# A change to a kernel

A Trainium2 kernel in Tile for eight cores. Each change is traced through the code before it is run; then its result is given, and at the end why.

## The inputs

From the reference program:

~~~python
kernel_name = 'mk_rec_standalone_d1_rec_eca47e'
def setup_float32(seed: int = 0):
    np.random.seed(seed)
    _w = jnp.asarray
    def _rec_inputs():
        import jax
        import jax.numpy as jnp
        _rk = jax.random.key(0)
        r_x = -0.000520686 + 1.00062 * jax.random.normal(jax.random.fold_in(_rk, 1), (4096, 32, 16), jnp.float32)
        return r_x
    r_x = _rec_inputs()
    def _L0_rec_setup():
        import jax, jax.numpy as jnp
        import numpy as np
        EPS = 1e-05
        ROWS, FIELDS, EMB = (4096, 32, 16)
        def _batchnorm(h, gamma, beta):
            mean = jnp.mean(h, axis=(0, 2), keepdims=True)
            var = jnp.var(h, axis=(0, 2), keepdims=True)
            return (h - mean) * jax.lax.rsqrt(var + EPS) * gamma[None, :, None] + beta[None, :, None]
        def _cin_layer(out, x, W, b, gamma, beta):
            r, _, e = x.shape
            h = jnp.einsum('rne,rfe->rnfe', out, x).reshape(r, -1, e)
            h = jnp.einsum('rce,oc->roe', h, W) + b[None, :, None]
            return _batchnorm(h, gamma, beta)
        key = jax.random.key(0)
        k = jax.random.split(key, 5)
        x = jax.random.normal(k[0], (ROWS, FIELDS, EMB), dtype=jnp.float32)
        W1 = jax.random.normal(k[1], (128, 1024), dtype=jnp.float32) * (1.0 / np.sqrt(1024))
        b1 = jax.random.normal(k[2], (128,), dtype=jnp.float32) * 0.01
        W2 = jax.random.normal(k[3], (128, 2048), dtype=jnp.float32) * (1.0 / np.sqrt(2048))
        b2 = jax.random.normal(k[4], (128,), dtype=jnp.float32) * 0.01
        g1 = jnp.ones((128,), jnp.float32)
        beta1 = jnp.zeros((128,), jnp.float32)
        g2 = jnp.ones((128,), jnp.float32)
        beta2 = jnp.zeros((128,), jnp.float32)
        return {'x': x, 'W1': W1, 'b1': b1, 'g1': g1, 'beta1': beta1, 'W2': W2, 'b2': b2, 'g2': g2, 'beta2': beta2}
    _L0_rec_all = _L0_rec_setup()
    _L0_rec_in = {k: v for k, v in _L0_rec_all.items() if k in ('W1', 'b1', 'g1', 'beta1', 'W2', 'b2', 'g2', 'beta2', )}
    del _L0_rec_all
    return {
        "r_x": r_x,
        "L0_rec_W1": _L0_rec_in["W1"],
        "L0_rec_b1": _L0_rec_in["b1"],
        "L0_rec_g1": _L0_rec_in["g1"],
        "L0_rec_beta1": _L0_rec_in["beta1"],
        "L0_rec_W2": _L0_rec_in["W2"],
        "L0_rec_b2": _L0_rec_in["b2"],
        "L0_rec_g2": _L0_rec_in["g2"],
        "L0_rec_beta2": _L0_rec_in["beta2"],
    }
def setup_inputs():
    return {k: jnp.asarray(v).astype(jnp.bfloat16) for k, v in setup_float32(0).items()}
~~~

## The kernel

This version passes the check below.

~~~python
from concourse import mybir
import concourse.bass as bass
MARKS = (0, 1, 2, 3, 8, 12, 16)
GROUPS = [(0, 1, 3), (0, 4, 3), (1, 4, 3), (2, 4, 3), (4, 5, 1), (3, 4, 3)]
POOL_GROUP = 5
ALL = [list(range(8))]
EPS = 1e-5
NTOK = 65536.0
def input_shard_spec():
    return {"r_x": (("core_a", "core_b", "hbm"), None, None)}
def kernel(tc, ins, outs):
    nc = tc.nc
    bf, f32 = mybir.dt.bfloat16, mybir.dt.float32
    A = mybir.ActivationFunctionType
    O = mybir.AluOpType
    X = mybir.AxisListType.X
    E = mybir.EngineType
    x, out = ins["r_x"], outs[0]
    diffs = set([0])
    for i, j, n in GROUPS:
        for k in range(n):
            d = (MARKS[j + k] - MARKS[i]) % 32
            diffs.add(min(d, 32 - d))
    assert diffs == set(range(17))
    with (
        tc.sbuf_pool(name="cst", bufs=1) as cp,
        tc.sbuf_pool(name="wrk", bufs=1) as wp,
        tc.tile_pool(name="dr", bufs=1, space=bass.MemoryType.DRAM) as dp,
        tc.psum_pool(name="ps", bufs=1) as pp,
        tc.manual_schedule(engines={E.PE, E.DVE, E.Activation, E.Pool, E.SP}),
    ):
        early = tc.sbuf_pool(name="early", bufs=1)
        ep = early.__enter__()
        cnt = [0]
        def psum(shape, dtype, bank):
            cnt[0] += 1
            return pp.tile(shape, dtype, name=f"ps{cnt[0]}", offset=2048 * bank)
        def p1_tile():
            return ep.tile([128, 3, 512], bf, name="p1", tag="p1", bufs=7)
        def psq_tile():
            return ep.tile([128, 1, 512], bf, name="psq", tag="psq", bufs=2)
        spare = {"p1": [p1_tile()], "psq": [psq_tile()]}
        wz = ep.tile([128, 512], bf, name="wz")
        nc.vector.memset(wz[:], 0.0)
        def keep_warm(n, bank):
            pz = psum([128, 512], f32, bank)
            for _ in range(n):
                nc.tensor.matmul(pz[:], lhsT=wz[:, 0:128], rhs=wz[:], start=True, stop=True)
        xs = ep.tile([128, 4, 32, 16], bf, name="xs")
        xv = x.rearrange("(p a) f e -> p a (f e)", a=4)
        w1 = ep.tile([128, 1024], bf, name="w1")
        w2 = ep.tile([128, 2048], bf, name="w2")
        nc.sync.dma_start(out=xs[:, 0].rearrange("p f e -> p (f e)"), in_=xv[:, 0])
        nc.scalar.dma_start(out=xs[:, 1].rearrange("p f e -> p (f e)"), in_=xv[:, 1])
        nc.scalar.dma_start(out=w1[:], in_=ins["L0_rec_W1"][:, :])
        nc.scalar.dma_start(out=w2[:], in_=ins["L0_rec_W2"][:, :])
        nc.sync.dma_start(out=xs[:, 2:4].rearrange("p a f e -> p a (f e)"), in_=xv[:, 2:4])
        warm = cp.tile([128, 1], f32, name="warm")
        nc.vector.memset(warm[:], 1.0)
        nc.scalar.activation(out=warm[:], in_=warm[:], func=A.Sqrt)
        ident = cp.tile([128, 128], bf, name="ident")
        nc.gpsimd.memset(ident[:], 1.0)
        nc.gpsimd.affine_select(out=ident[:], in_=ident[:], compare_op=O.is_equal, fill=0.0, base=0,
                                pattern=[[-1, 128]], channel_multiplier=1)
        perm = ep.tile([128, 6, 4, 32], bf, name="perm")
        idq = ident[:].rearrange("p (q f) -> p q f", q=4)
        for n_, m in enumerate(MARKS[1:]):
            nc.vector.tensor_copy(out=perm[:, n_, :, 0 : 32 - m], in_=idq[:, :, m:32])
            nc.vector.tensor_copy(out=perm[:, n_, :, 32 - m : 32], in_=idq[:, :, 0:m])
        gb_raw = cp.tile([128, 4], bf, name="gb_raw")
        e16 = cp.tile([64, 128], f32, name="e16")
        nc.gpsimd.memset(e16[:], 0.0)
        for i in range(4):
            nc.gpsimd.affine_select(out=e16[:], in_=e16[:], compare_op=O.not_equal, fill=1.0, base=-16 * i,
                                    pattern=[[-1, 16], [0, 8]], channel_multiplier=1)
        mask4 = cp.tile([64, 4], f32, name="mask4")
        nc.gpsimd.memset(mask4[:], 1.0)
        nc.gpsimd.affine_select(out=mask4[:], in_=mask4[:], compare_op=O.is_ge, fill=0.0, base=0,
                                pattern=[[-16, 4]], channel_multiplier=1)
        nc.gpsimd.affine_select(out=mask4[:], in_=mask4[:], compare_op=O.is_ge, fill=0.0, base=15,
                                pattern=[[16, 4]], channel_multiplier=-1)
        m1 = cp.tile([8, 128], bf, name="m1")
        nc.gpsimd.memset(m1[:], 1.0)
        nc.gpsimd.affine_select(out=m1[:], in_=m1[:], compare_op=O.is_equal, fill=0.0, base=0,
                                pattern=[[0, 16], [1, 8]], channel_multiplier=-1)
        m2 = cp.tile([8, 4, 8, 4], bf, name="m2")
        nc.gpsimd.memset(m2[:], 0.0)
        for j in range(4):
            nc.gpsimd.memset(m2[:, j, :, j], -1.0 / NTOK)
        nc.gpsimd.affine_select(out=m2[:], in_=m2[:], compare_op=O.is_equal, fill=0.0, base=0,
                                pattern=[[0, 4], [1, 8], [0, 4]], channel_multiplier=-1)
        we = ep.tile([128, 48, 48], bf, name="we")
        w1v = w1[:].rearrange("o (u v) -> o u v", u=32)
        def wdiag(u0, v0):
            return bass.AP(we.tensor, 48 * u0 + v0, [list(we.ap[0]), [49, 32]])
        wslot, pairs = {}, [None] * 17
        n0 = 1
        for g, (i, j, n) in enumerate(GROUPS):
            for k in range(n):
                half = (MARKS[j + k] - MARKS[i]) % 32 == 16
                wslot[g, k] = 16 if half else n0
                pairs[wslot[g, k]] = (MARKS[i], MARKS[j + k])
                n0 += not half
        pairs[0] = (0, 0)
        wsum = ep.tile([128, 16, 32], bf, name="wsum")
        def weight_sums(g, eng):
            i, j, n = GROUPS[g]
            n -= (g, n - 1) in wslot and wslot[g, n - 1] == 16
            u, v, dv = MARKS[i], MARKS[j], MARKS[j + 1] - MARKS[j] if n > 1 else 1
            a, b = wdiag(u, v), wdiag(v, u)
            a = bass.AP(a.tensor, a.offset, [a.ap[0], [dv, n], [49, 32]])
            b = bass.AP(b.tensor, b.offset, [b.ap[0], [48 * dv, n], [49, 32]])
            eng.tensor_tensor(out=wsum[:, wslot[g, 0] : wslot[g, 0] + n], in0=a, in1=b, op=O.add)
        rt = [ep.tile([128, 6, 512], bf, name=f"rt{a}") for a in range(4)]
        xt = cp.tile([128, 4, 512], bf, name="xt")
        w1t = ep.tile([128, 17, 128], bf, name="w1t")
        def xpose(dst, a):
            for k in range(4):
                for q in range(4):
                    nc.tensor.transpose(dst[32 * q : 32 * q + 32, 128 * k : 128 * k + 128], xs[:, a, :, 4 * k + q], ident[:])
        def rotmm(a, n, bank):
            t = psum([128, 512], f32, bank)
            nc.tensor.matmul(t[:], lhsT=perm[:, n].rearrange("p q f -> p (q f)"), rhs=xt[:, a], start=True, stop=True)
            return rt[a][:, n], t[:]
        xd1 = [None] + [dp.tile([4, 64, 512], bf, name=f"xd1_{a}") for a in range(1, 4)]
        xd2 = [dp.tile([32, 4, 512], bf, name=f"xd2_{a}") for a in range(4)]
        def spread(a):
            for h in range(2):
                nc.sync.dma_start(out=xd1[a][:, 32 * h : 32 * h + 32], in_=xt[:, a])
        def rotate(a):
            nc.sync.dma_start(out=rt[a][:, 0:3], in_=bass.AP(xd1[a].tensor, 512, [[64 * 512, 4], [512, 32], [1, 1536]]))
            for m in (4, 5, 6):
                nc.sync.dma_start(out=rt[a][:, m - 1], in_=xd1[a][:, MARKS[m] : MARKS[m] + 32])
        def write2(a):
            if a < 3:
                nc.sync.dma_start(out=xd2[a][:].rearrange("f q t -> q f t"), in_=xt[:, a])
                return
            for g in range(2):
                nc.sync.dma_start(out=xd2[a][:].rearrange("f q t -> f (q t)").rearrange("f (g q t) -> g q f t", g=2, q=4)[g],
                                  in_=xt[:, a, 256 * g : 256 * g + 256])
        psq0 = ep.tile([128, 1, 512], bf, name="psq0")
        keep_warm(5, 5)
        px = [psum([128, 1024], bf, b) for b in (7, 6)]
        xpose(px[0][:, 0:512], 0)
        nc.vector.tensor_copy(out=xt[:, 0], in_=px[0][:, 0:512])
        xpose(px[1][:, 0:512], 1)
        nc.vector.tensor_copy(out=xt[:, 1], in_=px[1][:, 0:512])
        spread(1)
        nc.vector.tensor_copy(out=we[:, 0:32, 0:32], in_=w1v)
        rots = [rotmm(0, n, n) for n in range(4)]
        for n in range(3):
            nc.scalar.copy(out=rots[n][0], in_=rots[n][1])
        nc.vector.tensor_copy(out=we[:, 0:32, 32:48], in_=we[:, 0:32, 0:16])
        nc.vector.tensor_copy(out=we[:, 32:48], in_=we[:, 0:16])
        for g in range(6):
            weight_sums(g, nc.vector if g < 2 else nc.gpsimd)
        xpose(px[1][:, 512:1024], 2)
        nc.vector.tensor_copy(out=xt[:, 2], in_=px[1][:, 512:1024])
        spread(2)
        rotate(1)
        rotate(2)
        rots.append(rotmm(0, 4, 0))
        rots.append(rotmm(0, 5, 1))
        nc.scalar.copy(out=rots[3][0], in_=rots[3][1])
        nc.vector.tensor_copy(out=rots[5][0], in_=rots[5][1])
        nc.scalar.copy(out=rots[4][0], in_=rots[4][1])
        def rest_of_x():
            xpose(px[0][:, 512:1024], 3)
            nc.scalar.copy(out=xt[:, 3], in_=px[0][:, 512:1024])
            spread(3)
            write2(0)
            for k, nm in enumerate(("g1", "beta1", "g2", "beta2")):
                nc.sync.dma_start(out=gb_raw[:, k : k + 1], in_=ins["L0_rec_" + nm][:].unsqueeze(1))
            rotate(3)
        def xsrc(a, j):
            s = xd2[a][:].rearrange("(f j) q t -> j f q t", j=4)[j]
            return s.rearrange("f q t -> f (q t)").unsqueeze(0).to_broadcast([16, 8, 2048])
        def weights(b):
            pw = psum([128, 4, 128], bf, (4, 5, 4, 5)[b])
            for d in range(4 * b, 4 * b + 4):
                for q in range(4):
                    nc.tensor.transpose(pw[32 * q : 32 * q + 32, d % 4], wsum[:, d] if d else wdiag(0, 0), ident[:])
            nc.scalar.copy(out=w1t[:, 4 * b : 4 * b + 4], in_=pw[:])
        def weights16():
            pw = psum([128, 128], bf, 6)
            for q in range(4):
                nc.tensor.transpose(pw[32 * q : 32 * q + 32], wdiag(*pairs[16]), ident[:])
            nc.scalar.copy(out=w1t[:, 16], in_=pw[:])
        weights(0)
        nc.scalar.activation(out=psq0[:, 0], in_=xt[:, 0], func=A.Square)
        psel = psum([128, 512], f32, 6)
        for j in range(4):
            nc.tensor.matmul(psel[:, 128 * j : 128 * j + 128], lhsT=m1[:], start=True, stop=True,
                             rhs=m2[:, j].rearrange("b f j -> b (f j)").unsqueeze(1).to_broadcast([8, 4, 32]))
        sel = cp.tile([128, 4, 128], bf, name="sel")
        nc.scalar.copy(out=sel[:].rearrange("p j f -> p (j f)"), in_=psel[:])
        stp = [[cp.tile([128, (13, 16)[l]], f32, name=f"stp{l}{k}") for k in range(2)] for l in range(2)]
        st0 = cp.tile([128, 3, 2], f32, name="st0")
        st1 = cp.tile([128, 2, 2], f32, name="st1")
        nc.gpsimd.memset(st0[:], 0.0)
        sdt = [cp.tile([128, 6], f32, name=f"sdt{k}") for k in range(2)]
        for l in range(2):
            nc.gpsimd.memset(stp[l][0][:], 0.0)
            nc.gpsimd.memset(stp[l][1][:], 0.0)
            nc.gpsimd.memset(stp[l][1][:, (12, 15)[l] : (13, 16)[l]], EPS / 8.0)
            nc.gpsimd.memset(sdt[l][:], 0.0)
        nc.gpsimd.memset(sdt[1][64:128, 4:5], EPS / 8.0)
        dup = cp.tile([128, 64], bf, name="dup")
        gb = cp.tile([128, 4], f32, name="gb")
        bn = cp.tile([128, 2], f32, name="bn")
        b16 = cp.tile([128, 2], f32, name="b16")
        bm = cp.tile([64, 4], f32, name="bm")
        def pool_consts():
            nc.gpsimd.tensor_tensor(out=dup[:], in0=ident[:, 0:64], in1=ident[:, 64:128], op=O.add)
            nc.gpsimd.tensor_copy(out=gb[:], in_=gb_raw[:])
            for l in range(2):
                nc.gpsimd.tensor_scalar(out=bn[:, l : l + 1], in0=gb[:, 2 * l + 1 : 2 * l + 2], scalar1=NTOK, scalar2=None, op0=O.mult)
            for l in range(2):
                nc.gpsimd.tensor_scalar(out=b16[:, l : l + 1], in0=gb[:, 2 * l + 1 : 2 * l + 2], scalar1=16.0, scalar2=None, op0=O.mult)
            nc.gpsimd.tensor_scalar(out=bm[:], in0=mask4[:], scalar1=bn[0:64, 0:1], scalar2=None, op0=O.mult)
        zs = {}
        def newz(l, a):
            zs[l, a] = wp.tile([128, 2048], bf, name="z", tag="z", bufs=6)
            return zs[l, a]
        def esum(z, dst, lo, n=2048):
            t = wp.tile([128, 1024], bf, name="tree", tag="tree", bufs=1)
            nc.vector.tensor_tensor(out=t[lo:, 0 : n // 2], in0=z[lo:, 0 : n // 2], in1=z[lo:, n // 2 : n], op=O.add)
            while n > 512:
                n //= 2
                nc.vector.tensor_tensor(out=t[lo:, 0 : n // 2], in0=t[lo:, 0 : n // 2], in1=t[lo:, n // 2 : n], op=O.add)
            nc.vector.tensor_tensor(out=dst, in0=t[lo:, 0:128], in1=t[lo:, 128:256], op=O.add)
        def src(a, m, n):
            return rt[a][:, m - 1 : m - 1 + n] if m else xt[:, a : a + 1]
        def sq(a):
            p = spare["psq"].pop() if spare["psq"] else psq_tile()
            nc.scalar.activation(out=p[:, 0], in_=src(a, 0, 1)[:, 0], func=A.Square)
            return p
        def prod(a, g):
            i, j, n = GROUPS[g]
            eng = nc.gpsimd if g == POOL_GROUP or g == 4 and a in (1, 2) else nc.vector
            p = spare["p1"].pop() if spare["p1"] else p1_tile()
            in0 = src(a, i, 1)
            eng.tensor_tensor(out=p[:, 0:n], in0=in0.to_broadcast([128, n, 512]) if n > 1 else in0,
                              in1=src(a, j, n), op=O.mult)
            return p
        def l1mm(acc, p, d, k, first, last, half=None):
            for q in range(4):
                s = slice(32 * q, 32 * q + 32)
                if half is None:
                    nc.tensor.matmul(acc[q], lhsT=w1t[s, d, :], rhs=p[s, k, :], start=first, stop=last)
                    continue
                for g in range(2):
                    nc.tensor.matmul(acc[q][64 * g : 64 * g + 64, 256 * half : 256 * half + 256],
                                     lhsT=w1t[s, d, 64 * half : 64 * half + 64], rhs=p[s, k, 256 * g : 256 * g + 256],
                                     start=first, stop=last)
        def bank_sum(t, z, dst):
            nc.vector.tensor_scalar(out=z, in0=t, scalar1=1.0, scalar2=0.0, op0=O.mult, op1=O.add, accum_out=dst)
        def bank_id(t, z, dst):
            nc.scalar.activation(out=z, in_=t, func=A.Identity, accum_out=dst)
        def bank_sq(t, dst):
            n = t.shape[1]
            junk = cp.tile([128, 1024], bf, name="junk", tag="junk", bufs=1)
            nc.scalar.activation(out=junk[:, 0:n], in_=t, func=A.Square, scale=1.0 / 256.0, accum_out=dst)
        hx, xx = {}, {}
        def load_x(a, j):
            xx[a, j] = wp.tile([128, 2048], bf, name="xx", tag="xx", bufs=8)
            nc.sync.dma_start(out=xx[a, j][:], in_=xsrc(a, j))
        def load_h(a, i):
            hx[a, i] = wp.tile([128, 2048], bf, name="hx", tag="hx", bufs=8)
            if a < 3:
                nc.sync.dma_start(out=hx[a, i][:],
                                  in_=zs[0, a][16 * i : 16 * i + 16, :].unsqueeze(1).to_broadcast([16, 8, 2048]))
                return
            for g in range(2):
                nc.sync.dma_start(out=hx[a, i][:, 1024 * g : 1024 * g + 1024],
                                  in_=zs[0, a][64 * g + 16 * i : 64 * g + 16 * i + 16, 0:1024].unsqueeze(1).to_broadcast([16, 8, 1024]))
        def load_xh(a, part=slice(0, 8)):
            for f, n in (((load_x, 0), (load_h, 0), (load_x, 1), (load_x, 2), (load_x, 3),
                          (load_h, 1), (load_h, 2), (load_h, 3))[part]):
                f(a, n)
        sqs = {0: psq0}
        for a in range(4):
            bank = 4 * (a % 2)
            if a < 2:
                acc = [psum([128, 1024], f32, bank + 2 * h) for h in range(2)]
                accq = [acc[q // 2][:, 512 * (q % 2) : 512 * (q % 2) + 512] for q in range(4)]
            else:
                accq = [psum([128, 512], f32, bank + q)[:] for q in range(4)]
            if a == 3:
                sta0 = cp.tile([128, 2, 8, 6], f32, name="sta0")
                cm0 = tc.collective(replica_groups=ALL, shared_outs=[sta0[:]], sems=1)
                cc0 = cm0.__enter__()
            ps = {0: prod(a, 0)}
            ps[POOL_GROUP] = prod(a, POOL_GROUP)
            for g in range(1, 5):
                ps[g] = prod(a, g)
            if a in (1, 2):
                t, zp, b = pending
                if b == 0:
                    bank_sum(t[:], zp[:, 1024:2048], stp[0][0][:, 2:3])
                else:
                    bank_sum(t[:, 512:1024], zp[:, 1536:2048], stp[0][0][:, 8:9])
                    bank_id(t[:, 0:512], zp[:, 1024:1536], stp[0][0][:, 3:4])
                bank_sq(t[:], stp[0][1][:, 2 + b : 3 + b])
            half = 0 if a == 3 else None
            l1mm(accq, sqs[a], 0, 0, True, False, half)
            if a == 0:
                weights(1)
                weights16()
            for g in range(6):
                for k in range(GROUPS[g][2]):
                    l1mm(accq, ps[g], wslot[g, k], k, False, g == 5 and k == 2, half)
                if (a, g) == (0, 0):
                    weights(2)
                    weights(3)
                if (a, g) == (0, 1):
                    rest_of_x()
            if a == 3:
                pool_consts()
            for b in {0: (1, 2), 1: (3,)}.get(a, ()):
                sqs[b] = sq(b)
            if a < 3:
                z = newz(0, a)
            if a < 2:
                bank_id(acc[0][:], z[:, 0:1024], stp[0][0][:, a : a + 1])
                bank_sq(acc[0][:], stp[0][1][:, a : a + 1])
                pending = (acc[1], z, a)
            elif a == 2:
                acc2 = accq
        acc3, ps3 = accq, ps
        load_xh(0, slice(0, 5))
        early.__exit__(None, None, None)
        late = tc.tile_pool(name="late", bufs=1, reuse_waits="tile")
        lp = late.__enter__()
        rcv1 = lp.tile([128, 8, 256], bf, name="rcv1")
        rA = lp.tile([128, 8, 384], bf, name="rA")
        rB = lp.tile([128, 8, 128], bf, name="rB")
        ot = lp.tile([128, 8, 4, 192], bf, name="ot")
        P2 = {}
        def prod2(a, c):
            P2[a, c] = lp.tile([128, 2048], bf, name="p2", tag="p2", bufs=16)
            eng = nc.gpsimd if c in ((2, 6, 10, 14), (3, 7, 11, 15), (3, 7, 11, 15), (3, 7, 11))[a] else nc.vector
            eng.tensor_tensor(out=P2[a, c][:], in0=hx[a, c // 4][:], in1=xx[a, c % 4][:], op=O.mult)
        w2v = w2[:].rearrange("o (i p j) -> o i j p", i=4, j=4)
        z2, z3 = zs[0, 2], newz(0, 3)
        s2c = lambda k, q: stp[0][k][:, 4 + q : 5 + q]
        for q in range(4):
            (bank_sum if q else bank_id)(acc2[q], z2[:, 512 * q : 512 * q + 512], s2c(0, q))
            bank_sq(acc2[q], s2c(1, q))
        pw2 = psum([128, 4, 4, 128], bf, 0)
        for i in range(4):
            for j in range(4):
                nc.tensor.transpose(pw2[:, i, j], w2v[:, i, j], ident[:])
        raw = cp.tile([128, 4, 64], f32, name="raw")
        pr = psum([128, 3, 64], f32, 2)
        def row_sums(b):
            for e in range(16):
                nc.tensor.matmul(pr[:, b], lhsT=zs[0, b][:, 128 * e : 128 * e + 128], rhs=ident[:, 64:128], start=e == 0, stop=e == 15)
        row_sums(0)
        row_sums(1)
        for q in range(4):
            t = acc3[q][:, 0:256]
            bank_sum(t, z3[:, 256 * q : 256 * q + 256], stp[0][0][:, 9 + q : 10 + q])
            if q != 1:
                bank_sq(t, st0[:, 2, 1:2] if q == 3 else stp[0][1][:, 8 + q : 9 + q])
        junk2 = cp.tile([128, 256], bf, name="junk2")
        nc.vector.scalar_tensor_tensor(out=junk2[:], in0=z3[:, 256:512], scalar=1.0 / 65536.0, in1=z3[:, 256:512], op0=O.mult, op1=O.mult,
                                       accum_out=st0[:, 1, 1:2])
        l1mm(acc3, sqs[3], 0, 0, True, False, 1)
        for g in range(6):
            for k in range(GROUPS[g][2]):
                l1mm(acc3, ps3[g], wslot[g, k], k, False, g == 5 and k == 2, 1)
        w2t = cp.tile([128, 4, 4, 128], bf, name="w2t")
        nc.scalar.copy(out=w2t[:].rearrange("p i j o -> p (i j o)"), in_=pw2[:].rearrange("p i j o -> p (i j o)"))
        def gather(dst, *parts):
            with tc.collective(replica_groups=ALL, shared_outs=[dst[:]], sems=1) as cc:
                (recv,) = cc.sems
                n = 0
                for o, i in parts:
                    n += cc.remote_dma_broadcast_einops(o, i, remote_sem=recv, repeat="R p f -> S p R f")
                cc.wait_inc(recv, n, acquire=[dst[:]])
        staD = cp.tile([128, 2, 8, 2], f32, name="staD")
        cmd = []
        def stats_out():
            for k in range(2):
                nc.vector.tensor_reduce(out=st0[0:64, 0, k : k + 1], in_=stp[0][k][0:64], op=O.add, axis=X)
                nc.vector.tensor_reduce(out=st0[64:128, 0, k : k + 1], in_=stp[0][k][64:128, 9 - k : 13 - k], op=O.add, axis=X)
            n = 0
            for h in range(2):
                n += cc0.remote_dma_broadcast_einops(sta0[0:64, h], st0[64 * h : 64 * h + 64].rearrange("p t k -> p (t k)"),
                                                     remote_sem=cc0.sems[0], repeat="R p f -> S p R f")
            cc0.wait_inc(cc0.sems[0], n, acquire=[sta0[:]])
            cm0.__exit__(None, None, None)
            cmd.append(tc.collective(replica_groups=ALL, shared_outs=[staD[:]], sems=1))
            cmd.append(cmd[0].__enter__())
            return sta0[:].rearrange("p h r (t k) -> p k (h r t)", k=2)
        def stats_in(nm, sta, p):
            tot = cp.tile([128, 2], f32, name=f"tot{nm}")
            nc.vector.tensor_reduce(out=tot[p], in_=sta[p], op=O.add, axis=X)
            v = cp.tile([128, 3], f32, name=f"v{nm}")
            nc.vector.scalar_tensor_tensor(out=v[p, 0:1], in0=tot[p, 0:1], scalar=1.0 / NTOK / NTOK, in1=tot[p, 0:1],
                                           op0=O.mult, op1=O.mult)
            nc.vector.tensor_scalar(out=v[p, 0:1], in0=tot[p, 1:2], scalar1=v[p, 0:1], scalar2=EPS,
                                    op0=O.subtract, op1=O.max)
            nc.scalar.activation(out=v[p, 0:1], in_=v[p, 0:1], func=A.Sqrt)
            if nm == "d":
                nc.vector.tensor_scalar(out=v[p, 2:3], in0=tot[p, 0:1], scalar1=-16.0 / NTOK, scalar2=None, op0=O.mult)
            elif nm == "2":
                nc.vector.tensor_scalar(out=v[p, 2:3], in0=tot[p, 0:1], scalar1=-16.0 / NTOK, scalar2=gb[:, 2:3], op0=O.mult, op1=O.mult)
            nc.vector.reciprocal(out=v[p, 1:2], in_=v[p, 0:1])
            return tot if nm == "h" else v[p, 2:3], v[p, 1:2]
        def affine(nm, mean, rstd, gam, bet16, p=slice(0, 128)):
            ab = cp.tile([128, 2], f32, name=f"ab{nm}")
            nc.vector.tensor_scalar(out=ab[p, 0:1], in0=rstd, scalar1=gam, scalar2=None, op0=O.mult)
            nc.vector.scalar_tensor_tensor(out=ab[p, 1:2], in0=mean, scalar=ab[p, 0:1], in1=bet16,
                                           op0=O.mult, op1=O.add)
            return ab
        for c in range(2):
            P2[0, c] = lp.tile([128, 2048], bf, name="p2", tag="p2", bufs=16)
        def part(eng, c, lo, hi):
            eng.tensor_tensor(out=P2[0, c][:, lo:hi], in0=hx[0, 0][:, lo:hi], in1=xx[0, c][:, lo:hi], op=O.mult)
        part(nc.gpsimd, 0, 0, 1536)
        sta = stats_out()
        part(nc.vector, 0, 1536, 2048)
        part(nc.vector, 1, 0, 1024)
        prod2(0, 2)
        tot, rstd = stats_in("h", sta, slice(0, 64))
        gate = dp.tile([64, 96], f32, name="gate")
        nc.sync.dma_start(out=gate[:], in_=sta0[0:64].rearrange("p h r f -> p (h r f)"))
        load_xh(0, slice(5, 8))
        for a in range(1, 4):
            write2(a)
        load_xh(1)
        sn4 = cp.tile([64, 2, 4], f32, name="sn4")
        nc.vector.tensor_scalar(out=sn4[:, 0], in0=mask4[:], scalar1=rstd, scalar2=gb[0:64, 0:1], op0=O.mult, op1=O.mult)
        pe_ = psum([128, 8], f32, 3)
        nc.tensor.matmul(pe_[:, 0:4], lhsT=e16[:], rhs=sn4[:, 0], start=True, stop=True)
        nc.vector.scalar_tensor_tensor(out=sn4[:, 1], in0=sn4[:, 0], scalar=tot[0:64, 0:1], in1=bm[:], op0=O.mult, op1=O.subtract)
        pe2 = psum([128, 8], f32, 1)
        nc.tensor.matmul(pe2[:, 0:4], lhsT=e16[:], rhs=sn4[:, 1], start=True, stop=True)
        sc = cp.tile([128, 2, 4], f32, name="sc")
        w2s = cp.tile([128, 4, 4, 128], bf, name="w2s")
        w2n = cp.tile([128, 4, 4, 128], bf, name="w2n")
        nc.vector.tensor_scalar(out=w2s[:, 0], in0=w2t[:, 0], scalar1=pe_[:, 0:1], scalar2=None, op0=O.mult)
        nc.scalar.copy(out=sc[:, 0], in_=pe_[:, 0:4])
        nc.scalar.copy(out=sc[:, 1], in_=pe2[:, 0:4])
        row_sums(2)
        for i in range(1, 4):
            nc.scalar.activation(out=w2s[:, i], in_=w2t[:, i], func=A.Copy, scale=sc[:, 0, i : i + 1])
            if i == 1:
                nc.scalar.copy(out=raw[:, 0:3], in_=pr[:])
        for i in range(4):
            nc.scalar.activation(out=w2n[:, i], in_=w2t[:, i], func=A.Copy, scale=sc[:, 1, i : i + 1])
        load_xh(2)
        load_xh(3)
        for q in range(4):
            bank_id(acc3[q][:, 256:512], z3[:, 1024 + 256 * q : 1280 + 256 * q], sdt[0][:, q : q + 1])
            bank_sq(acc3[q][:, 256:512], sdt[1][:, q : q + 1])
        part(nc.vector, 1, 1024, 2048)
        for c in range(3, 16):
            prod2(0, c)
            if c == 11:
                nc.vector.tensor_tensor(out=w2n[:, 0:2], in0=w2n[:, 0:2], in1=w2n[:, 2:4], op=O.add)
                nc.vector.tensor_tensor(out=w2n[:, 0], in0=w2n[:, 0], in1=w2n[:, 1], op=O.add)
        vt = cp.tile([128, 128], bf, name="vt")
        vt3 = cp.tile([128, 128], bf, name="vt3")
        nc.gpsimd.memset(vt3[:], 0.0)
        ones = cp.tile([128, 128], f32, name="ones")
        nc.gpsimd.memset(ones[:], 1.0)
        dg = cp.tile([128, 2, 64], f32, name="dg")
        nc.gpsimd.memset(dg[:], 0.0)
        d2a = cp.tile([128, 384], bf, name="d2a")
        d2b = cp.tile([128, 128], bf, name="d2b")
        def linear(accq, a, start, stop):
            for q in range(4):
                s = slice(32 * q, 32 * q + 32)
                nc.tensor.matmul(accq[q], lhsT=vt[s, :], rhs=xt[s, a, :], start=start, stop=stop)
        def chunk(accq, a, c, q, start, stop):
            nc.tensor.matmul(accq[q], lhsT=w2s[:, c // 4, c % 4, :],
                             rhs=P2[a, c][:, 512 * q : 512 * q + 512], start=start, stop=stop)
        def evac2(acc, a):
            z = newz(1, a)
            nc.scalar.activation(out=z[:], in_=acc[:], func=A.Identity, accum_out=stp[1][0][:, 3 + a : 4 + a])
            nc.scalar.activation(out=acc[:], in_=acc[:], func=A.Square, scale=1.0 / 256.0,
                                 accum_out=stp[1][1][:, 3 + a : 4 + a])
        acc = [psum([128, 512], f32, q) for q in range(4)]
        accq = [t[:] for t in acc]
        for c, q in ((0, 0), (0, 1), (0, 3), (1, 0), (1, 1), (0, 2), (1, 3), (1, 2)):
            chunk(accq, 0, c, q, c == 0, False)
        for c in range(2, 16):
            for q in range(4):
                chunk(accq, 0, c, q, False, False)
            if c == 12:
                pv = psum([128, 128], f32, 4)
                for k in range(4):
                    nc.tensor.matmul(pv[:], lhsT=sel[:, k, :], rhs=w2n[:, 0, k, :], start=k == 0, stop=k == 3)
                nc.scalar.copy(out=vt[:], in_=pv[:])
                nc.scalar.copy(out=vt3[96:128], in_=pv[96:128])
                pr = psum([128, 64], f32, 5)
                for e in range(8):
                    nc.tensor.matmul(pr[:], lhsT=z3[:, 1024 + 128 * e : 1152 + 128 * e], rhs=dup[:], start=e == 0, stop=e == 7)
                nc.scalar.copy(out=raw[:, 3], in_=pr[:])
        linear(accq, 0, False, True)
        z = newz(1, 0)
        for q in range(4):
            bank_id(accq[q], z[:, 512 * q : 512 * q + 512], stp[1][0][:, q : q + 1])
            bank_sq(accq[q], stp[1][1][:, q : q + 1])
        std = cp.tile([128, 2], f32, name="std")
        for k in range(2):
            nc.vector.tensor_reduce(out=sdt[k][64:128, 5:6], in_=stp[0][k][64:128, 0 : 9 - k], op=O.add, axis=X)
        for k in range(2):
            nc.vector.tensor_reduce(out=std[:, k : k + 1], in_=sdt[k][:], op=O.add, axis=X)
        for c in range(16):
            prod2(1, c)
            if c == 3:
                n = 0
                for h, o in enumerate((64, 0)):
                    n += cmd[1].remote_dma_broadcast_einops(staD[64:128, h], std[o : o + 64], remote_sem=cmd[1].sems[0], repeat="R p f -> S p R f")
                cmd[1].wait_inc(cmd[1].sems[0], n, acquire=[staD[:]])
                cmd[0].__exit__(None, None, None)
        ov = out.rearrange("(r p a) c -> p r (a c)", r=8, p=128)
        for a in range(1, 4):
            if a < 3:
                acc = psum([128, 2048], f32, 4 * (a % 2))
                accq = [acc[:, 512 * q : 512 * q + 512] for q in range(4)]
            else:
                units = [(256 * u, 256) for u in range(7)] + [(1792, 128), (1920, 128)]
                acc3 = [psum([128, n], f32, (4 + b) % 8) for b, (lo, n) in enumerate(units)]
                accq = [t[:] for t in acc3]
            if a == 1:
                linear(accq, a, True, False)
            elif a == 2:
                pass
            else:
                def unit_linear(us):
                    for u in us:
                        lo, n = units[u]
                        q, o = lo // 256 % 4, lo // 1024 * 256 + lo % 256
                        nc.tensor.matmul(accq[u], lhsT=vt[32 * q : 32 * q + 32, :], rhs=xt[32 * q : 32 * q + 32, 3, o : o + n],
                                         start=True, stop=False)
                def unit_chunk(u, c):
                    lo, n = units[u]
                    nc.tensor.matmul(accq[u], lhsT=w2s[:, c // 4, c % 4, :], rhs=P2[3, c][:, lo : lo + n],
                                     start=False, stop=c == 15)
                unit_linear(range(4))
            if a < 3:
                for c in range(16):
                    for q in range(4):
                        chunk(accq, a, c, q, a == 2 and c == 0, a == 1 and c == 15)
                    if (a, c) == (2, 9):
                        pb = psum([128, 2, 64], f32, 4)
                        nc.tensor.matmul(pb[:].rearrange("p k c -> p (k c)"), lhsT=ones[:], rhs=dg[:].rearrange("p k c -> p (k c)"),
                                         start=True, stop=True)
                        nc.scalar.copy(out=dg[:], in_=pb[:])
                if a == 2:
                    linear(accq, a, False, True)
                for c in range(6):
                    prod2(a + 1, c)
                if a == 1:
                    totd, rstdd = stats_in("d", staD[:].rearrange("p h r k -> p k (h r)"), slice(64, 128))
                    abd = affine("d", totd, rstdd, gb[64:128, 0:1], b16[64:128, 0:1], slice(64, 128))
                    for k in range(2):
                        nc.vector.tensor_scalar(out=dg[64:128, k], in0=ident[64:128, 64:128], scalar1=abd[64:128, k : k + 1],
                                                scalar2=None, op0=O.mult)
                evac2(acc, a)
                for c in range(6, 16):
                    if c == 6:
                        esum(zs[1, a - 1], d2a[:, 128 * (a - 1) : 128 * a], 0)
                    prod2(a + 1, c)
            else:
                esum(zs[1, 2], d2a[:, 256:384], 0)
                nc.vector.tensor_scalar(out=d2a[:], in0=d2a[:], scalar1=gb[:, 2:3], scalar2=None, op0=O.mult)
                gather(rA, (rA[:], d2a[:]))
                snd1 = cp.tile([128, 256], bf, name="snd1")
                s4 = snd1[:].rearrange("p (a c) -> p a c", a=4)
                nc.vector.tensor_tensor(out=raw[:], in0=raw[:], in1=dg[:, 0:1].to_broadcast([128, 4, 64]), op=O.mult)
                nc.vector.tensor_tensor(out=s4, in0=raw[:], in1=dg[:, 1:2].to_broadcast([128, 4, 64]), op=O.add)
                gather(rcv1, (rcv1[:], snd1[:]))
                nc.gpsimd.tensor_copy(out=ot[:, :, :, 0:64], in_=rcv1[:].rearrange("p r (a c) -> p r a c", a=4))
                z = newz(1, 3)
                t = wp.tile([128, 1024], bf, name="tree", tag="tree", bufs=1)
                for u, (lo, n) in enumerate(units):
                    if u == 0:
                        for c in range(16):
                            for v in range(4):
                                unit_chunk(v, c)
                    if u == 4:
                        unit_linear(range(4, 8))
                    if u == 8:
                        nc.tensor.matmul(accq[8], lhsT=vt3[:], rhs=xt[:, 3, 384:512], start=True, stop=False)
                    if u > 3:
                        for c in range(16):
                            unit_chunk(u, c)
                    bank_sum(acc3[u][:], z[:, lo : lo + n], stp[1][0][:, 6 + u : 7 + u] if u < 8 else st1[:, 1, 0:1])
                    if u < 8:
                        bank_sq(acc3[u][:], stp[1][1][:, 6 + u : 7 + u])
                    else:
                        zu = z[:, lo : lo + n]
                        nc.vector.scalar_tensor_tensor(out=junk2[:, 0:n], in0=zu, scalar=1.0 / 65536.0, in1=zu, op0=O.mult, op1=O.mult,
                                                       accum_out=st1[:, 1, 1:2])
                    if u == 7:
                        for k in range(2):
                            nc.vector.tensor_reduce(out=st1[:, 0, k : k + 1], in_=stp[1][k][:], op=O.add, axis=X)
                    w = n
                    d = z[:, lo : lo + n]
                    while w > 128:
                        w //= 2
                        e = t[:, 512 - w : 512]
                        nc.vector.tensor_tensor(out=e, in0=d[:, 0:w], in1=d[:, w : 2 * w], op=O.add)
                        d = e
                    if u == 0:
                        nc.vector.tensor_copy(out=t[:, 0:128], in_=d)
                    else:
                        nc.vector.tensor_tensor(out=d2b[:] if u == 8 else t[:, 0:128], in0=t[:, 0:128], in1=d, op=O.add)
        nc.vector.tensor_scalar(out=d2b[:], in0=d2b[:], scalar1=gb[:, 2:3], scalar2=None, op0=O.mult)
        sta1 = cp.tile([128, 8, 4], f32, name="sta1")
        with tc.collective(replica_groups=ALL, shared_outs=[sta1[:], rB[:]], sems=2) as cc:
            n0 = cc.remote_dma_broadcast_einops(sta1[:], st1[:].rearrange("p t k -> p (t k)"), remote_sem=cc.sems[0], repeat="R p f -> S p R f")
            n1 = cc.remote_dma_broadcast_einops(rB[:], d2b[:], remote_sem=cc.sems[1], repeat="R p f -> S p R f")
            cc.wait_inc(cc.sems[0], n0, acquire=[sta1[:]])
            cc.wait_inc(cc.sems[1], n1, acquire=[rB[:]])
        mean, rstd = stats_in("2", sta1[:].rearrange("p r (t k) -> p k (r t)", k=2), slice(0, 128))
        shift = cp.tile([128, 1], f32, name="shift")
        nc.vector.scalar_tensor_tensor(out=shift[:], in0=mean, scalar=rstd, in1=b16[:, 1:2], op0=O.mult, op1=O.add)
        def scale(t):
            nc.vector.tensor_scalar(out=t, in0=t, scalar1=rstd, scalar2=shift[:], op0=O.mult, op1=O.add)
        bank = [0]
        def turn(r, lo, hi, copy):
            pt = psum([128, 4, 128], bf, (5 + bank[0] % 4) % 8)
            bank[0] += 1
            for a in range(lo, hi):
                nc.tensor.transpose(pt[:, a], rA[:, r, 128 * a : 128 * a + 128] if a < 3 else rB[:, r], ident[:])
            copy(out=ot[:, r, lo:hi, 64:192], in_=pt[:, lo:hi])
            nc.sync.dma_start(out=ov[:, r, 192 * lo : 192 * hi], in_=ot[:, r, lo:hi].rearrange("p a c -> p (a c)"))
        scale(rA[:, 0, 0:256])
        nc.scalar.activation(out=rA[:, 0, 256:384], in_=rA[:, 0, 256:384], func=A.Identity, scale=rstd, bias=shift[:])
        turn(0, 0, 2, nc.scalar.copy)
        scale(rB[:, 0:2])
        turn(0, 2, 4, nc.scalar.copy)
        scale(rA[:, 1])
        scale(rA[:, 2:4])
        scale(rB[:, 2:4])
        turn(1, 0, 4, nc.vector.tensor_copy)
        for r in range(2, 8):
            turn(r, 0, 4, nc.scalar.copy)
            if r in (2, 4):
                scale(rA[:, r + 2 : r + 4])
                scale(rB[:, r + 2 : r + 4])
        late.__exit__(None, None, None)
~~~

## The check

Each version is built for the chip and then run in the instruction-level simulator with its race detector on. The run must end, and the outputs must be finite and agree with the reference within bounds. A version can fail by a data race, a semaphore race, a deadlock, NaN or inf, wrong values, a read of memory that it has not written, or a refusal by the build. The simulator fills memory that was never written with NaN and refuses most reads of bytes that still belong to an earlier tile. Tile gives a tile its slot at its first write; tiles of one tag take their slots in the order in which the code first writes them, while other ready work may be reordered; a deadlock over slots is found when the kernel is built.

## Change 1, to the kernel above

~~~diff
--- before.py
+++ after.py
@@ -182,7 +182,7 @@
                     nc.tensor.transpose(pw[32 * q : 32 * q + 32, d % 4], wsum[:, d] if d else wdiag(0, 0), ident[:])
             nc.scalar.copy(out=w1t[:, 4 * b : 4 * b + 4], in_=pw[:])
         def weights16():
-            pw = psum([128, 128], bf, 6)
+            pw = psum([128, 128], bf, 4)
             for q in range(4):
                 nc.tensor.transpose(pw[32 * q : 32 * q + 32], wdiag(*pairs[16]), ident[:])
             nc.scalar.copy(out=w1t[:, 16], in_=pw[:])
@@ -192,8 +192,6 @@
         for j in range(4):
             nc.tensor.matmul(psel[:, 128 * j : 128 * j + 128], lhsT=m1[:], start=True, stop=True,
                              rhs=m2[:, j].rearrange("b f j -> b (f j)").unsqueeze(1).to_broadcast([8, 4, 32]))
-        sel = cp.tile([128, 4, 128], bf, name="sel")
-        nc.scalar.copy(out=sel[:].rearrange("p j f -> p (j f)"), in_=psel[:])
         stp = [[cp.tile([128, (13, 16)[l]], f32, name=f"stp{l}{k}") for k in range(2)] for l in range(2)]
         st0 = cp.tile([128, 3, 2], f32, name="st0")
         st1 = cp.tile([128, 2, 2], f32, name="st1")
@@ -237,7 +235,7 @@
             return p
         def prod(a, g):
             i, j, n = GROUPS[g]
-            eng = nc.gpsimd if g == POOL_GROUP or g == 4 and a in (1, 2) else nc.vector
+            eng = nc.gpsimd if g == POOL_GROUP or g == 4 and a else nc.vector
             p = spare["p1"].pop() if spare["p1"] else p1_tile()
             in0 = src(a, i, 1)
             eng.tensor_tensor(out=p[:, 0:n], in0=in0.to_broadcast([128, n, 512]) if n > 1 else in0,
@@ -303,13 +301,15 @@
                     bank_id(t[:, 0:512], zp[:, 1024:1536], stp[0][0][:, 3:4])
                 bank_sq(t[:], stp[0][1][:, 2 + b : 3 + b])
             half = 0 if a == 3 else None
-            l1mm(accq, sqs[a], 0, 0, True, False, half)
             if a == 0:
                 weights(1)
                 weights16()
-            for g in range(6):
+                sel = cp.tile([128, 4, 128], bf, name="sel")
+                nc.scalar.copy(out=sel[:].rearrange("p j f -> p (j f)"), in_=psel[:])
+            l1mm(accq, sqs[a], 0, 0, True, False, half)
+            for g in (0, 1, 2, 3, 5, 4):
                 for k in range(GROUPS[g][2]):
-                    l1mm(accq, ps[g], wslot[g, k], k, False, g == 5 and k == 2, half)
+                    l1mm(accq, ps[g], wslot[g, k], k, False, g == 4, half)
                 if (a, g) == (0, 0):
                     weights(2)
                     weights(3)
~~~

### Trace

1. The diff, in order.
 - `weights16` puts its `pw` in PSUM bank 4 instead of 6.
 - The `sel` tile and its ACT copy from `psel` (bank 6) leave the setup code.
 - `prod`: group 4 runs on Pool for a = 1, 2, 3; only a = 3 is new.
 - In the a loop, `weights(1)`, `weights16()` and the moved `sel` copy now precede the first `l1mm` on `sqs[a]`. The group order becomes 0,1,2,3,5,4, and `last` becomes `g == 4`.

2. Bank 4 sequence. `weights(0)` takes bank 4 and ACT copies it into `w1t[:, 0:4]`. `weights(1)` takes bank 5. `weights16` takes bank 4, a [128,128] bf16 tile of 256 bytes per partition, and ACT copies it into `w1t[:, 16]`. `weights(2)` takes bank 4 and `weights(3)` bank 5. Could PE write bank 4 while ACT still reads `weights(0)`? Each `pw` is a fresh tile at offset 8192, so its first write depends on release of the overlapping tile, and that release depends on the ACT copy. Each such copy stands earlier in the code than the next writer, so no wait points forward. Next, the a = 1 accumulator takes banks 4-5 and 6-7, after all five.

3. Bank 6. `px[1]` is last read by DVE into `xt[:, 2]`, then `psel` is written by four matmuls with disjoint 128-column outputs, each `start=True, stop=True`. Its read now comes after `weights16`. Does anything take bank 6 in between? The a = 0 accumulators span banks 0-3, `weights(1)` is in 5, `weights16` in 4, and `px[0]` is in 7. The next owner is `acc[1]` of a = 1, whose first matmul comes after the `sel` copy in the code. The tile dependency covers it.

4. The name `sel`. It is bound when a == 0 inside the same function, and its only reader is `lhsT=sel[:, k, :]` at c == 12 of the second layer. ACT writes all 512 columns long before. The pool is still `cst`, with the same size.

5. Operands on PE. `weights(1)` needs `wsum` slots 4 to 7. Slots 4 and 5 come from DVE; 6 and 7 come from Pool group 2, which precedes it. `weights16` reads `wdiag(0,16)`, filled by the copies into `we`. Moving these ahead of the first `l1mm` makes PE wait on them sooner, yet no producer needs that `l1mm`: `prod(0, g)` uses spare or unused p1 slots and reads only `xt` and `rt`.

6. Group order against `w1t`. Slots: g0 is 1,2,3; g1 is 4,5,16; g2 is 6,7,8; g3 is 9,10,11; g4 is 12; g5 is 13,14,15. `weights(2)` and `weights(3)` run after g0, filling 8 to 15 before g2, g5 and g4. Nothing is read unwritten.

7. Flags. `sqs[a]` opens with `first=True`. `GROUPS[4]` has n = 1, so `g == 4` marks exactly one pass, now the final one, over all four q. With half = 0 both 64-row parts get it. The second a = 3 loop keeps `range(6)` with `g == 5 and k == 2`, consistently last there. Its `start` clears has_written bits, not data, per the Trainium skill on PSUM, and half 0 has already finished.

8. p1 slots, 7 for 24 tiles. Tile 12 (a=2, g0) reuses tile 5 (a=0, g4), now released last in a = 0. Tile 14 (a=2, g1) reuses tile 7 (a=1, g5). At a = 3, tile 23 (g4) reuses tile 16 (a=2, g3). Does any new tile wait on a later reader? Every `prod(a)` follows all `l1mm(a-1)` in code, so no. The a = 3 tiles stay held until the second half, with six of seven slots.

9. `prod(3,4)` on Pool: in0 `rt[3][:,3:4]` and in1 `rt[3][:,4:5]` are SBUF bf16 filled by `rotate(3)`; no PSUM operand. The open `cm0` is not used by it. Late tiles over this p1 slot wait for its PE readers, whose second-half matmuls come before the late writes in code.

10. Forecast. The riskiest new access is the delayed ACT read of `psel` against the a = 1 accumulator in banks 6-7; the `nc.scalar.copy` of `sel` in the a == 0 branch precedes that accumulator's first matmul and gates it. No fault was found, so a pass is expected.

Verdict before the run: it passes the check (chance of passing: 93 in 100).

### Result

The version passed the check.

## Why change 1 passed

A near version deadlocked:

~~~text
concourse.bass_interp.DeadlockException: Deadlock detected!
Tile ps15_362 (needed by I-363, InstMatmult from kernel.py::187) is waiting for a slot of tag 'offset=14336 bytes=2048 bufs=1 align_bytes=32' of pool 'ps' (bufs=1); all of that tag's slots are held by ps2_192.
Tile p1_513 (needed by I-514, InstTensorTensor from kernel.py::241) is waiting for a slot of tag 'p1' (without tag= or offset=, a tile's tag is its name) of pool 'early' (bufs=7); all of that tag's slots are held by p1_110, p1_334, p1_336, p1_338, p1_340, p1_342, p1_511.
If the tiles on a line above must be live at the same time, raise bufs= for their tag or give some of them another tag.
[cut]
~~~

From that version to this one:

~~~diff
--- before.py
+++ after.py
@@ -183,5 +183,5 @@
             nc.scalar.copy(out=w1t[:, 4 * b : 4 * b + 4], in_=pw[:])
         def weights16():
-            pw = psum([128, 128], bf, 7)
+            pw = psum([128, 128], bf, 4)
             for q in range(4):
                 nc.tensor.transpose(pw[32 * q : 32 * q + 32], wdiag(*pairs[16]), ident[:])
~~~

The change holds because `pw = psum([128, 128], bf, 4)` puts `weights16` behind a holder already finished with. Bank 4 was last used by `weights(0)`, whose ACT copy into `w1t[:, 0:4]` comes earlier in the code, so its release waits on nothing later. Bank 6 would likely not do now: the `sel` copy that frees `psel` has moved behind the ACT copy of `weights16()`, which would itself wait for that release (not run).

The near version named bank 7. The message's `offset=14336` is 2048 * 7. Counting `psum` calls, `ps2` is `px[0]` and `ps15` is the tile of `weights16`. `px[0]` is still needed: `rest_of_x` writes and copies `px[0][:, 512:1024]`, and it runs only at `(a, g) == (0, 1)`, after `weights16`. The PE transposes of `weights16` therefore wait for a release that needs later PE transposes; under `tc.manual_schedule` with PE listed, those likely stay behind in code order.

The `p1` line follows from it. The first `l1mm` calls are stuck behind that PE wait, so the six tiles of a = 0 and `p1_511` fill all seven slots.

The rule is from the code and message: a PSUM offset's slot is free only after the old tile's last use, and under `tc.manual_schedule` that use must not depend on work that stands behind the new tile's first write on the same listed engine.

On a chip. No chip run of this version is shown, and a pass in the simulator leaves that open.

The trace in hindsight. The forecast was right. Step 2 decided it: it asked who held bank 4 before `weights16` and found each freeing ACT copy earlier in the code than the next writer. Step 3 adds that `px[0]` sits in bank 7 and that the moved `sel` copy still precedes the a = 1 owner of bank 6. The `wslot` numbers, the 7 slots for 24 `p1` tiles and the operands `rt[3][:,3:4]` and `rt[3][:,4:5]` recount correctly.

Step 8's pairing of tile 12 with 5, 14 with 7 and 23 with 16 assumes slots are reused in turn, which the printed code does not fix; its conclusion does not need it. The pass settles the `p1` and bank order for the build, and the Pool product of a = 3 for the simulator.

To carry over. When a PSUM tile at a fixed bank is moved to another bank, or moved earlier, find the previous tile there and its last use, including a half used much later inside a helper. Under `tc.manual_schedule` with that engine listed, that use must not need later work on the engine on which the new tile's first write would wait, nor stand behind anything that waits for the new tile.
